# Batch-tile loading in the first pass: order of the opening loads and a two-part reload of the second tile

A Trainium2 kernel in raw Bass, reviewed for correctness before it was run.

## The reference

~~~python
import numpy as np
import jax
import jax.numpy as jnp
def _softmax(x, axis=-1):
    return jax.nn.softmax(x, axis=axis)
def _gelu(x):
    return jax.nn.gelu(x, approximate=True)
def _silu(x):
    return jax.nn.silu(x)
def _sigmoid(x):
    return jax.nn.sigmoid(x)
def _layernorm(x, axis=-1, eps=1e-05):
    m = jnp.mean(x, axis=axis, keepdims=True)
    v = jnp.var(x, axis=axis, keepdims=True)
    return (x - m) / jnp.sqrt(v + eps)
def _scatter_add(tgt, idx, src, axis=0):
    return tgt.at[idx].add(src)
def _segment_sum(src, seg, n):
    return jax.ops.segment_sum(src, seg, n)
kernel_name = 'mk_rec_standalone_d1_rec_r8_8d88cc'
def setup_inputs(seed: int=0):
    np.random.seed(seed)
    _w = jnp.asarray
    def _rec_inputs():
        import jax
        import jax.numpy as jnp
        _rk = jax.random.key(seed)
        r_x = -0.000125008 + 0.999885 * jax.random.normal(jax.random.fold_in(_rk, 1), (2048, 32, 64), jnp.float32)
        return r_x
    r_x = _rec_inputs()
    def _L0_rec_setup():
        import jax, jax.numpy as jnp
        import numpy as np
        B, N_FEAT, D = (2048, 32, 64)
        HID1, HID2, HOF = (1024, 512, 64)
        OUT = 1
        N_PAIRS = N_FEAT * (N_FEAT - 1) // 2
        EPS = 1e-05
        def _batchnorm(h, g, beta):
            m = jnp.mean(h, axis=0)
            v = jnp.var(h, axis=0)
            return g * (h - m) * jax.lax.rsqrt(v + EPS) + beta
        _IU, _JU = np.triu_indices(N_FEAT, k=1)
        key = jax.random.key(seed)
        ks = jax.random.split(key, 16)
        s = 0.02
        return {'x': jax.random.normal(ks[0], (B, N_FEAT, D), dtype=jnp.float32), 'W1': jax.random.normal(ks[1], (N_FEAT * D, HID1), dtype=jnp.float32) * s, 'b1': jnp.zeros((HID1,), jnp.float32), 'g1': jnp.ones((HID1,), jnp.float32), 'beta1': jnp.zeros((HID1,), jnp.float32), 'W2': jax.random.normal(ks[2], (HID1, HID2), dtype=jnp.float32) * s, 'b2': jnp.zeros((HID2,), jnp.float32), 'g2': jnp.ones((HID2,), jnp.float32), 'beta2': jnp.zeros((HID2,), jnp.float32), 'W3': jax.random.normal(ks[3], (HID2, HOF), dtype=jnp.float32) * s, 'b3': jnp.zeros((HOF,), jnp.float32), 'Wc': jax.random.normal(ks[4], (HOF + N_PAIRS, OUT), dtype=jnp.float32) * s, 'bc': jnp.zeros((OUT,), jnp.float32)}
    _L0_rec_all = _L0_rec_setup()
    _L0_rec_in = {k: v for k, v in _L0_rec_all.items() if k in ('W1', 'b1', 'g1', 'beta1', 'W2', 'b2', 'g2', 'beta2', 'W3', 'b3', 'Wc', 'bc')}
    del _L0_rec_all
    return {'r_x': r_x, 'L0_rec_W1': _L0_rec_in['W1'], 'L0_rec_b1': _L0_rec_in['b1'], 'L0_rec_g1': _L0_rec_in['g1'], 'L0_rec_beta1': _L0_rec_in['beta1'], 'L0_rec_W2': _L0_rec_in['W2'], 'L0_rec_b2': _L0_rec_in['b2'], 'L0_rec_g2': _L0_rec_in['g2'], 'L0_rec_beta2': _L0_rec_in['beta2'], 'L0_rec_W3': _L0_rec_in['W3'], 'L0_rec_b3': _L0_rec_in['b3'], 'L0_rec_Wc': _L0_rec_in['Wc'], 'L0_rec_bc': _L0_rec_in['bc']}
def reference(r_x, L0_rec_W1, L0_rec_b1, L0_rec_g1, L0_rec_beta1, L0_rec_W2, L0_rec_b2, L0_rec_g2, L0_rec_beta2, L0_rec_W3, L0_rec_b3, L0_rec_Wc, L0_rec_bc):
    import jax
    import jax.numpy as jnp
    def _L0_rec_ref(x, W1, b1, g1, beta1, W2, b2, g2, beta2, W3, b3, Wc, bc):
        import jax, jax.numpy as jnp
        import numpy as np
        B, N_FEAT, D = (2048, 32, 64)
        HID1, HID2, HOF = (1024, 512, 64)
        OUT = 1
        N_PAIRS = N_FEAT * (N_FEAT - 1) // 2
        EPS = 1e-05
        def _batchnorm(h, g, beta):
            m = jnp.mean(h, axis=0)
            v = jnp.var(h, axis=0)
            return g * (h - m) * jax.lax.rsqrt(v + EPS) + beta
        _IU, _JU = np.triu_indices(N_FEAT, k=1)
        gram = jnp.einsum('bnd,bmd->bnm', x, x)
        pairs = gram[:, _IU, _JU]
        flat = x.reshape(x.shape[0], -1)
        h = _batchnorm(jax.nn.relu(flat @ W1 + b1), g1, beta1)
        h = _batchnorm(jax.nn.relu(h @ W2 + b2), g2, beta2)
        hof = h @ W3 + b3
        inter = jnp.concatenate([hof, pairs], axis=1)
        return inter @ Wc + bc
    y = _L0_rec_ref(r_x, L0_rec_W1, L0_rec_b1, L0_rec_g1, L0_rec_beta1, L0_rec_W2, L0_rec_b2, L0_rec_g2, L0_rec_beta2, L0_rec_W3, L0_rec_b3, L0_rec_Wc, L0_rec_bc)
    return y
_drawn_inputs = setup_inputs
def setup_inputs(seed=0):
    import zlib
    import numpy as np
    out = dict(_drawn_inputs(seed))
    spreads = {'L0_rec_b1': (0.0, 2.0),
     'L0_rec_g1': (1.0, 0.6),
     'L0_rec_beta1': (0.0, 2.0),
     'L0_rec_b2': (0.0, 2.0),
     'L0_rec_g2': (1.0, 0.6),
     'L0_rec_beta2': (0.0, 0.8),
     'L0_rec_b3': (0.0, 2.0)}
    factors = {'L0_rec_W1': 2.777, 'L0_rec_W2': 2.77, 'L0_rec_W3': 2.716}
    for name, (base, spread) in spreads.items():
        noise = np.random.default_rng([zlib.crc32(name.encode()), seed]).standard_normal(out[name].shape)
        drawn = base * np.exp(spread * noise) if base else spread * noise
        out[name] = jnp.asarray(drawn.astype(out[name].dtype))
    for name, factor in factors.items():
        out[name] = (out[name] * factor).astype(out[name].dtype)
    return out
~~~

## The kernel before

This version passed the check below.

~~~python
import concourse.bass as bass
from concourse import mybir
from contextlib import ExitStack
FP32 = mybir.dt.float32
FP32R = mybir.dt.float32r
ALU = mybir.AluOpType
ACT = mybir.ActivationFunctionType
AX = mybir.AxisListType
P = 128
B, NF, D = 2048, 32, 64
F = NF * D
H1, H2, HO = 1024, 512, 64
EPS = 1e-5
NT = 512
TILES = B // NT
KT = F // P
DK = P // NF
HALF = H1 // 2
MT = HALF // P
K2 = H1 // P
M2 = H2 // P
XT_SLOTS = 8
HL_SLOTS = 4
W_STAGE = 4
PROD = 2
BLKS = NT // 32
HB = NT // 2
V_B = TILES + 1
V_END = V_B + TILES
LAG = HL_SLOTS
TURNED_EARLY = KT // 2
def build(nc, x, W1, b1, g1, beta1, W2, b2, g2, beta2, W3, b3, Wc, bc, out):
    ctx = ExitStack()
    with ctx:
        def sb(name, shape, dt=FP32):
            return ctx.enter_context(nc.sbuf_tensor(name, shape, dt))
        def sem(name):
            return ctx.enter_context(nc.semaphore(name))
        w_hl = sb("w_hl", [P, KT, 2, HALF], FP32R)
        x_hl = sb("x_hl", [P, HL_SLOTS, 2, NT], FP32R)
        xT = sb("xT", [P, XT_SLOTS, NT])
        x_raw = sb("x_raw", [P, BLKS, NT])
        h1 = sb("h1", [P, K2, TILES, NT])
        sum_in = sb("sum_in", [P, TILES, NT])
        pair_prod = sb("pair_prod", [P, PROD, NT])
        h2 = x_raw[:, :, :].rearrange("p (m n) c -> p m n c", m=M2)
        c1w2 = x_raw[:, 0, :]
        w2_raw = x_raw[:, 1:1 + K2, :]
        setup = h1[:, K2 - 2, :, :]
        ident = setup[:, 0, 0:P]
        c_full = setup[:, 0, P:2 * P].rearrange("p (j e) -> p j e", e=DK)
        ones = sb("ones", [P, P])
        c_raw = sb("c_raw", [P, NF])
        c_mask = sb("c_mask", [P, DK])
        c_hl = sb("c_hl", [P, 2, P], FP32R)
        NPAR = 3 * K2 + 3 * M2
        par_rows = setup[0:NPAR, 1, 0:P]
        par = sb("par", [P, NPAR])
        b1_c, g1_c, be1_c = (par[:, i * K2:(i + 1) * K2] for i in range(3))
        b2_c, g2_c, be2_c = (par[:, 3 * K2 + i * M2:3 * K2 + (i + 1) * M2] for i in range(3))
        w3 = xT[:, 0, 0:M2 * HO].rearrange("p (m h) -> p m h", m=M2)
        w3p = xT[:, 1, 0:M2 * HO].rearrange("p (m h) -> p m h", m=M2)
        wc_b, b3_b, b3p = (xT[:, 2, i * HO:(i + 1) * HO] for i in range(3))
        y_sb = xT[0:1, XT_SLOTS - TILES:, :]
        bc_b = sb("bc_b", [P, 1])
        w3c = sb("w3c", [P, M2])
        gw = sb("gw", [P, M2])
        bw = sb("bw", [P, M2])
        warm = sb("warm", [P, 1])
        k3 = sb("k3", [P, 1])
        kc = sb("kc", [P, 1])
        st1 = sb("st1", [P, K2, TILES, 6])
        st2 = sb("st2", [P, M2, TILES, 6])
        mv1 = sb("mv1", [P, K2, 2])
        mv2 = sb("mv2", [P, M2, 2])
        ve = sb("ve", [P, K2])
        sd = sb("sd", [P, K2])
        r0 = sb("r0", [P, K2])
        nt = sb("nt", [P, K2])
        a1 = sb("a1", [P, K2])
        c1 = sb("c1", [P, K2])
        b2f = sb("b2f", [P, M2])
        v2 = sb("v2", [P, M2])
        s2 = sb("s2", [P, M2])
        s2s = sb("s2s", [P, 1])
        ps = [ctx.enter_context(nc.psum_tensor(f"ps{i}", [P, NT], FP32)) for i in range(8)]
        ps_par = ps[7][:, 0:NPAR]
        ps_b2 = ps[7][:, 64:64 + M2]
        ps_y = [ps[4 + n][0:1, :] for n in range(TILES)]
        ps_k = ps[0][0:1, 0:1]
        x_first = sem("x_first")
        x_loaded = sem("x_loaded")
        w_loaded = [sem(f"w_loaded{k}") for k in range(KT)]
        w2_loaded = sem("w2_loaded")
        c_loaded = sem("c_loaded")
        par_loaded = sem("par_loaded")
        l3_loaded = sem("l3_loaded")
        y_stored = sem("y_stored")
        pool_set = sem("pool_set")
        par_turned = sem("par_turned")
        par_ready = sem("par_ready")
        c_split = sem("c_split")
        c_built = sem("c_built")
        turned = sem("turned")
        x_hi = sem("x_hi")
        x_lo = sem("x_lo")
        w_hi = sem("w_hi")
        w_lo = sem("w_lo")
        pe_steps = sem("pe_steps")
        m_done = sem("m_done")
        prod_done = sem("prod_done")
        sum_done = sem("sum_done")
        h1_ready = sem("h1_ready")
        st1_done = sem("st1_done")
        ve_ready = sem("ve_ready")
        sd_ready = sem("sd_ready")
        a1_ready = sem("a1_ready")
        w2_hi = sem("w2_hi")
        w2_lo = sem("w2_lo")
        c1w2_added = sem("c1w2_added")
        h_hi = sem("h_hi")
        h_lo = sem("h_lo")
        pe_steps2 = sem("pe_steps2")
        b2_done = sem("b2_done")
        b2_ready = sem("b2_ready")
        m2_done = sem("m2_done")
        h2_ready = sem("h2_ready")
        h2_added = sem("h2_added")
        v2_ready = sem("v2_ready")
        s2_ready = sem("s2_ready")
        k_done = sem("k_done")
        kc_ready = sem("kc_ready")
        y_done = sem("y_done")
        y_ready = sem("y_ready")
        dve_chain = sem("dve_chain")
        x_v = x.rearrange("(n j g) i d -> n j g (i d)", n=TILES, j=32)
        w1_v = W1.rearrange("(i t e) n -> t i e n", t=KT, e=DK)
        VE = [K2 // 2, K2 // 2] + [1] * M2
        AT_W2 = list(range(TURNED_EARLY + 1, KT, 2))
        def turned_slot(many, k):
            if many and k >= XT_SLOTS:
                return h1[:, MT + (k - XT_SLOTS) // TILES, (k - XT_SLOTS) % TILES, :]
            return xT[:, k % XT_SLOTS, :]
        def w_stage(s, k):
            return h1[:, k // TILES, k % TILES, :] if s == 0 else h1[:, K2 - 2, k % W_STAGE, :]
        def load_x(eng, n, quarters, done, groups=slice(0, BLKS)):
            for q in quarters:
                eng.dma_start(x_raw[32 * q:32 * q + 32, groups, :],
                              x_v[n, :, groups, q * NT:(q + 1) * NT]).then_inc(done, 16)
        def reload_x(eng, v, n, quarters):
            eng.wait_ge(turned, v * KT)
            load_x(eng, n, quarters, x_loaded)
        def row(tiles):
            return tiles.rearrange("p n c -> p (n c)")
        def by_rows(tile):
            return tile.rearrange("p (g j) -> p g j", j=32)
        block = ctx.enter_context(nc.Block())
        @block.sync
        def _(sp):
            def load_w1(s, k):
                if s:
                    sp.wait_ge(w_hi, KT + max(k - W_STAGE + 1, 0))
                    sp.wait_ge(w_lo, KT + max(k - W_STAGE + 1, 0))
                sp.dma_start(w_stage(s, k), w1_v[k, :, :, s * HALF:(s + 1) * HALF]).then_inc(w_loaded[k], 16)
            half1 = slice(BLKS // 2, BLKS)
            load_w1(0, 0)
            load_x(sp, 0, (0, 1), x_first, slice(0, BLKS // 2))
            for k in range(1, 4):
                load_w1(0, k)
            load_x(sp, 0, (0,), x_loaded, half1)
            load_w1(0, 4)
            load_x(sp, 0, (1,), x_loaded, half1)
            for k in range(5, KT):
                load_w1(0, k)
            for i, v in enumerate((b1, g1, beta1)):
                sp.dma_start(par_rows[i * K2:(i + 1) * K2, :],
                             v.rearrange("(m p) -> m p", p=P)).then_inc(par_loaded, 16)
            for i, v in enumerate((b2, g2, beta2)):
                sp.dma_start(par_rows[3 * K2 + i * M2:3 * K2 + (i + 1) * M2, :],
                             v.rearrange("(m p) -> m p", p=P)).then_inc(par_loaded, 16)
            sp.wait_ge(pool_set, 1)
            for i in range(NF - 1):
                at = HO + i * (2 * NF - i - 1) // 2
                src = Wc[at:at + NF - 1 - i, :].rearrange("a o -> o a").to_broadcast([DK, NF - 1 - i])
                sp.dma_start(c_raw[DK * i:DK * i + DK, i + 1:NF], src).then_inc(c_loaded, 16)
            with sp.Fori(1, TILES) as n:
                reload_x(sp, n + 1, n, (0, 1))
            reload_x(sp, V_B, 0, (0, 1))
            sp.wait_ge(c_split, 2)
            for k in range(KT):
                load_w1(1, k)
            with sp.Fori(1, TILES) as n:
                reload_x(sp, n + V_B, n, (0, 1))
            sp.wait_ge(turned, V_END * KT)
            sp.dma_start(w2_raw, W2.rearrange("(k p) n -> p k n", p=P)).then_inc(w2_loaded, 16)
            sp.wait_ge(x_lo, V_END * KT)
            sp.dma_start(w3, W3.rearrange("(m p) h -> p m h", p=P)).then_inc(l3_loaded, 16)
            sp.dma_start(wc_b, Wc[0:HO, :].rearrange("a o -> o a").to_broadcast([P, HO])).then_inc(l3_loaded, 16)
            sp.dma_start(b3_b, b3.rearrange("(o a) -> o a", o=1).to_broadcast([P, HO])).then_inc(l3_loaded, 16)
            sp.dma_start(bc_b[:, :], bc.rearrange("(o a) -> o a", o=1).to_broadcast([P, 1])).then_inc(l3_loaded, 16)
            sp.wait_ge(y_ready, TILES)
            sp.dma_start(out.rearrange("(o c) e -> o (c e)", o=1),
                         y_sb.rearrange("o n c -> o (n c)")).then_inc(y_stored, 16)
            sp.wait_ge(y_stored, 16)
        @block.gpsimd
        def _(pool):
            pool.memset(c_raw[:, :], 0.0).then_inc(pool_set, 1)
            pool.memset(ones[:, :], 1.0).then_inc(pool_set, 1)
            pool.memset(ident, 0.0).then_inc(pool_set, 1)
            pool.wait_ge(pool_set, 3)
            pool.affine_select(out=ident, in_=ident, compare_op=ALU.not_equal, fill=1.0, base=0,
                               pattern=[[-1, P]], channel_multiplier=1).then_inc(pool_set, 1)
            for s in range(2):
                for k in range(KT):
                    pool.wait_ge(w_loaded[k], 16 * (s + 1))
                    pool.wait_ge(w_hi, s * KT + k + 1)
                    if s:
                        pool.wait_ge(pe_steps, (V_B - 1) * KT + k + 1)
                    pool.tensor_tensor(w_hl[:, k, 1, :], w_stage(s, k),
                                       w_hl[:, k, 0, :].bitcast(FP32), ALU.subtract).then_inc(w_lo, 1)
        @block.scalar
        def _(act):
            load_x(act, 0, (2, 3), x_first, slice(0, BLKS // 2))
            act.wait_ge(pool_set, 2)
            act.copy(warm[:, :], ones[:, 0:1])
            def hi_of_w1(s, k):
                act.wait_ge(w_loaded[k], 16 * (s + 1))
                if s:
                    act.wait_ge(pe_steps, (V_B - 1) * KT + k + 1)
                act.copy(w_hl[:, k, 0, :], w_stage(s, k)).then_inc(w_hi, 1)
            def hi_of_x(v, k, many, cols=slice(0, NT), first=False):
                act.wait_ge(turned, v * KT + k + 1)
                if not (first and k < HL_SLOTS):
                    act.wait_ge(pe_steps, v * KT + k - HL_SLOTS + 1)
                act.copy(x_hl[:, k % HL_SLOTS, 0, cols], turned_slot(many, k)[:, cols]).then_inc(x_hi, 1)
            def relu1(s, v, n):
                for m in range(MT):
                    if m < MT - 1:
                        act.wait_ge(m_done, (v - 2) * (MT - 1) + m + 1)
                    else:
                        act.wait_ge(pe_steps, v * KT)
                    act.activation(h1[:, s * MT + m, n, :], ps[m][:, :], ACT.Relu,
                                   bias=b1_c[:, s * MT + m:s * MT + m + 1]).then_inc(h1_ready, 1)
            def root(n):
                act.wait_ge(ve_ready, n + 1)
                act.activation(sd[:, 0:VE[n]], ve[:, 0:VE[n]], ACT.Sqrt).then_inc(sd_ready, 1)
            def hi_of_w2(k):
                act.wait_ge(a1_ready, 1 + k // (K2 // 2))
                act.wait_ge(w2_loaded, 16)
                act.wait_ge(pe_steps, (V_END - 1) * KT + k + 1)
                act.activation(w_hl[:, k, 0, :], w2_raw[:, k, :], ACT.Copy, scale=a1[:, k:k + 1]).then_inc(w2_hi, 1)
            def hi_of_h1(n, k, first):
                if first:
                    act.wait_ge(pe_steps, (V_END - 1) * KT + K2 + k + 1)
                    if k >= K2 // 2:
                        act.wait_ge(h1_ready, 2 * TILES * MT)
                else:
                    act.wait_ge(pe_steps2, (n - 1) * K2 + k + 1)
                act.copy(w_hl[:, K2 + k, 0, :], h1[:, k, n, :]).then_inc(h_hi, 1)
            def relu2(n):
                for m in range(M2):
                    if m < M2 - 1:
                        act.wait_ge(m2_done, n * (M2 - 1) + m + 1)
                    else:
                        act.wait_ge(pe_steps2, (n + 1) * K2)
                    act.activation(h2[:, m, n, :], ps[m][:, :], ACT.Relu, bias=b2f[:, m:m + 1]).then_inc(h2_ready, 1)
            def tile1(s, v, n, n_next):
                many = s == 0
                for k in range(KT):
                    if k == HL_SLOTS - 1:
                        relu1(s, v, n - 1)
                    hi_of_x(v, k, many)
                    if k == TURNED_EARLY + 1 and n_next is not None:
                        reload_x(act, v + 1, n_next, (2, 3))
                    if n_next is None and k == TURNED_EARLY:
                        root(0)
                    if n_next is None and k in AT_W2:
                        hi_of_w2(AT_W2.index(k))
            for k in range(KT):
                hi_of_w1(0, k)
                if k == 0:
                    load_x(act, 0, (2, 3), x_loaded, slice(BLKS // 2, BLKS))
                hi_of_x(0, k, True, slice(0, HB), first=True)
            for k in range(KT):
                hi_of_x(1, k, True, slice(HB, NT))
                if k == TURNED_EARLY + 1:
                    reload_x(act, 2, 1, (2, 3))
                if k == KT - 2:
                    act.wait_ge(c_built, 1)
                    act.copy(c_hl[:, 0, :], c_full[:, :, :].rearrange("p j e -> p (j e)")).then_inc(c_split, 1)
            act.wait_ge(par_ready, 1)
            act.wait_ge(w_lo, KT)
            with act.Fori(1, TILES - 1) as n:
                tile1(0, n + 1, n, n + 1)
            tile1(0, V_B - 1, TILES - 1, 0)
            for k in range(KT):
                if k == HL_SLOTS - 1:
                    relu1(0, V_B, TILES - 1)
                hi_of_w1(1, k)
                hi_of_x(V_B, k, True)
                if k == TURNED_EARLY + 1:
                    reload_x(act, V_B + 1, 1, (2, 3))
            act.wait_ge(prod_done, TILES * KT - LAG + 1)
            act.wait_ge(w_lo, 2 * KT)
            with act.Fori(1, TILES - 1) as n:
                tile1(1, n + V_B, n, n + 1)
            tile1(1, V_END - 1, TILES - 1, None)
            for k in range(K2 // 2):
                hi_of_h1(0, k, True)
            relu1(1, V_END, TILES - 1)
            for k in range(K2 // 2, K2):
                hi_of_h1(0, k, True)
            root(1)
            for k in range(K2 // 2, K2):
                hi_of_w2(k)
            with act.Fori(1, TILES) as n:
                for k in range(K2):
                    if k == K2 - 1:
                        act.wait_ge(b2_ready, 1)
                        relu2(n - 1)
                    hi_of_h1(n, k, False)
            for m in range(M2):
                act.wait_ge(m2_done, (TILES - 1) * (M2 - 1) + m + 1)
                act.activation(h2[:, m, TILES - 1, :], ps[m][:, :], ACT.Relu, bias=b2f[:, m:m + 1]).then_inc(h2_ready, 1)
                root(2 + m)
            act.wait_ge(kc_ready, 1)
            for n in range(1, TILES, 2):
                act.wait_ge(y_done, n + 1)
                act.activation(y_sb[:, n, :].rearrange("o (j g) -> o g j", g=BLKS), by_rows(ps_y[n]), ACT.Identity,
                               bias=kc[0:1, 0:1]).then_inc(y_ready, 1)
        @block.tensor
        def _(pe):
            def three(acc, w_hi_ap, w_lo_ap, x_hi_ap, x_lo_ap, start, stop):
                pe.matmul(acc, w_hi_ap, x_hi_ap, start=start, stop=False)
                pe.matmul(acc, w_hi_ap, x_lo_ap, start=False, stop=False)
                return pe.matmul(acc, w_lo_ap, x_hi_ap, start=False, stop=stop)
            def tile1(s, v, pairs=None, cols=slice(0, NT), weights_new=False, reuse_banks=True):
                for k in range(KT):
                    hi, lo = x_hl[:, k % HL_SLOTS, 0, cols], x_hl[:, k % HL_SLOTS, 1, cols]
                    pe.wait_ge(x_hi, v * KT + k + 1)
                    pe.wait_ge(x_lo, v * KT + k + 1)
                    if weights_new:
                        pe.wait_ge(w_hi, s * KT + k + 1)
                        pe.wait_ge(w_lo, s * KT + k + 1)
                    for m in range(MT):
                        if k == 0 and reuse_banks:
                            pe.wait_ge(h1_ready, (v - 2) * MT + m + 1)
                        wc = slice(m * P, (m + 1) * P)
                        mm = three(ps[m][:, cols], w_hl[:, k, 0, wc], w_hl[:, k, 1, wc], hi, lo, k == 0, k == KT - 1)
                        if k == KT - 1 and m < MT - 1 and cols.stop == NT:
                            mm.then_inc(m_done, 1)
                    if pairs is not None:
                        if not isinstance(pairs, int) or pairs or k >= 2:
                            pe.wait_ge(prod_done, pairs * KT + k - 1)
                        elif k == 0:
                            pe.wait_ge(c_split, 2)
                        mm = three(ps[4 + k % 2][:, :], c_hl[:, 0, :], c_hl[:, 1, :], hi, lo, True, True)
                    mm.then_inc(pe_steps, 1)
            tile1(0, 0, cols=slice(0, HB), weights_new=True, reuse_banks=False)
            pe.wait_ge(pool_set, 4)
            pe.wait_ge(par_loaded, 96)
            pe.transpose(ps_par, par_rows, ident[0:NPAR, 0:NPAR]).then_inc(par_turned, 1)
            tile1(0, 1, cols=slice(HB, NT), reuse_banks=False)
            tile1(0, 2, pairs=0)
            with pe.Fori(2, TILES) as n:
                tile1(0, n + 1, pairs=n - 1)
            tile1(1, V_B, pairs=TILES - 1, weights_new=True)
            with pe.Fori(1, TILES) as n:
                tile1(1, n + V_B)
            def step2(n, k, first, m_from=0, m_to=M2):
                pe.wait_ge(h_hi, n * K2 + k + 1)
                pe.wait_ge(h_lo, n * K2 + k + 1)
                if first:
                    pe.wait_ge(w2_hi, k + 1)
                    pe.wait_ge(w2_lo, k + 1)
                for m in range(m_from, m_to):
                    if k == 0:
                        if first:
                            pe.wait_ge(h1_ready, (2 * TILES - 1) * MT + m + 1)
                        else:
                            pe.wait_ge(h2_ready, (n - 1) * M2 + m + 1)
                    cols = slice(m * P, (m + 1) * P)
                    mm = three(ps[m][:, :], w_hl[:, k, 0, cols], w_hl[:, k, 1, cols],
                               w_hl[:, K2 + k, 0, :], w_hl[:, K2 + k, 1, :], k == 0, k == K2 - 1)
                    if k == K2 - 1 and (m < M2 - 1 or m_from):
                        mm.then_inc(m2_done, 1)
                    elif m == M2 - 1 and not m_from:
                        mm.then_inc(pe_steps2, 1)
            for k in range(K2):
                step2(0, k, True)
                if k == K2 - 2:
                    pe.wait_ge(c1w2_added, K2)
                    for m in range(M2):
                        mm = pe.matmul(ps_b2[:, m:m + 1], c1w2[:, m * P:(m + 1) * P], ones[:, 0:1],
                                       start=True, stop=True)
                    mm.then_inc(b2_done, 1)
            with pe.Fori(1, TILES - 1) as n:
                for k in range(K2):
                    step2(n, k, False)
            for m in range(M2):
                for k in range(K2):
                    step2(TILES - 1, k, False, m, m + 1)
            for n in range(TILES):
                pe.wait_ge(h2_added, M2 - 2 + n + 1)
                pe.matmul(ps_y[n], ones[:, 0:1], sum_in[:, n, :], start=True, stop=False)
            pe.wait_ge(v2_ready, 1)
            for n in range(TILES):
                pe.matmul(ps_y[n], v2[:, M2 - 1:M2], h2[:, M2 - 1, n, :], start=False, stop=True).then_inc(y_done, 1)
                if n == 0:
                    pe.wait_ge(s2_ready, 1)
                    pe.matmul(ps_k, s2s[:, 0:1], ones[:, 0:1], start=True, stop=True).then_inc(k_done, 1)
        @block.vector
        def _(dve):
            chain = [0]
            def link(ins):
                chain[0] += 1
                ins.then_inc(dve_chain, 1)
                dve.wait_ge(dve_chain, chain[0])
            def build_c():
                dve.wait_ge(pool_set, 4)
                link(dve.tensor_reduce(c_mask[:, :], ident.rearrange("p (i e) -> p e i", e=DK), AX.X, ALU.max))
                dve.wait_ge(c_loaded, 16 * (NF - 1))
                for e in range(DK):
                    last = dve.tensor_scalar(c_full[:, :, e], c_raw[:, :], c_mask[:, e:e + 1], None, ALU.mult)
                last.then_inc(c_built, 1)
                dve.wait_ge(c_split, 1)
                dve.tensor_tensor(c_hl[:, 1, :], c_full[:, :, :].rearrange("p j e -> p (j e)"),
                                  c_hl[:, 0, :].bitcast(FP32), ALU.subtract).then_inc(c_split, 1)
            def turn(v, k, many, half=None, reused=True, pairs_prev=None):
                if k == 0:
                    if half == 0:
                        dve.wait_ge(x_first, 64)
                    else:
                        dve.wait_ge(x_loaded, v * 64)
                if not many and k >= XT_SLOTS:
                    dve.wait_ge(x_lo, v * KT + k - XT_SLOTS + 1)
                elif reused:
                    dve.wait_ge(x_lo, (v - 1) * KT + (k if many or pairs_prev is not None else k + XT_SLOTS) + 1)
                    if pairs_prev is not None:
                        dve.wait_ge(prod_done, pairs_prev * KT + k + 1)
                g = slice(0, BLKS) if half is None else slice(half * BLKS // 2, (half + 1) * BLKS // 2)
                cols = slice(g.start * 32, g.stop * 32)
                dve.transpose(turned_slot(many, k)[:, cols],
                              x_raw[:, g, :].rearrange("p b (i d) -> p b i d", d=D)[:, :, :, DK * k:DK * k + DK]
                              ).then_inc(turned, 1)
            def lo_of_x(v, k, many, cols, first):
                dve.wait_ge(x_hi, v * KT + k + 1)
                if not (first and k < HL_SLOTS):
                    dve.wait_ge(pe_steps, v * KT + k - HL_SLOTS + 1)
                dve.tensor_tensor(x_hl[:, k % HL_SLOTS, 1, cols], turned_slot(many, k)[:, cols],
                                  x_hl[:, k % HL_SLOTS, 0, cols].bitcast(FP32), ALU.subtract).then_inc(x_lo, 1)
            def product(v, n, pairs, k):
                first = isinstance(pairs, int) and pairs == 0
                dve.wait_ge(pe_steps, v * KT + k + 1)
                if k > PROD or (k and not first):
                    dve.wait_ge(sum_done, pairs * (KT - 1) + max(k - PROD, 0))
                dst = sum_in[:, n, :] if k == 0 else pair_prod[:, k % PROD, :]
                dve.tensor_tensor(dst, ps[4 + k % 2][:, :], turned_slot(True, k), ALU.mult).then_inc(prod_done, 1)
            def add_up(n, pairs, k):
                dve.wait_ge(prod_done, pairs * KT + k + 1)
                if k >= 2:
                    dve.wait_ge(sum_done, pairs * (KT - 1) + k - 1)
                dve.tensor_tensor(sum_in[:, n, :], sum_in[:, n, :], pair_prod[:, k % PROD, :],
                                  ALU.add).then_inc(sum_done, 1)
            def stats1(s, v, n, m):
                dve.wait_ge(h1_ready, (v - 2) * MT + m + 1)
                dve.bn_stats(st1[:, s * MT + m, n, :], h1[:, s * MT + m, n, :]).then_inc(st1_done, 1)
            def tile1(v, many, half=None, now=None, before=None, stats=None, many_next=True, last=False):
                cols = slice(0, NT) if half is None else slice(half * HB, (half + 1) * HB)
                for k in range(KT):
                    if k < LAG and before:
                        product(v - 1, *before, KT + k - LAG)
                    if k >= LAG and now:
                        product(v, *now, k - LAG)
                    lo_of_x(v, k, many, cols, half == 0)
                    for kk in (2 * k + 1, 2 * k + 2):
                        if kk < KT:
                            turn(v, kk, many, half, half is None, before and before[1])
                    if k == KT - 1 and not last:
                        if half == 0:
                            turn(1, 0, True, 1, False)
                        else:
                            turn(v + 1, 0, many_next, None, True, now and now[1])
                    if k <= LAG and before:
                        add_up(*before, KT + k - LAG - 1)
                    if k >= LAG + 2 and now:
                        add_up(*now, k - LAG - 1)
                    if stats and HL_SLOTS <= k < HL_SLOTS + MT:
                        stats1(stats[0], v, stats[1], k - HL_SLOTS)
                    if half == 1 and k == KT // 2:
                        dve.wait_ge(par_turned, 1)
                        dve.tensor_copy(par[:, :], ps_par).then_inc(par_ready, 1)
                    if half == 1 and k == KT - 2:
                        build_c()
                    if last and k < MT:
                        aggregate1(k)
                    if last and k == TURNED_EARLY:
                        fold_scale(g1_c, be1_c, mv1, a1, c1, 0, MT, 0).then_inc(a1_ready, 1)
                    if last and k in AT_W2:
                        lo_of_w2(AT_W2.index(k))
                        add_c1w2(AT_W2.index(k))
            def aggregate1(m):
                dve.wait_ge(st1_done, (m // MT + 1) * TILES * MT)
                link(dve.bn_aggr(mv1[:, m, :], st1[:, m, :, :].rearrange("p t s -> p (t s)")))
            def fold_scale(g, be, mv, a, c, lo, hi, batch):
                w = hi - lo
                dve.tensor_scalar(ve[:, 0:w], mv[:, lo:hi, 1], EPS, None, ALU.add).then_inc(ve_ready, 1)
                dve.wait_ge(sd_ready, batch + 1)
                link(dve.reciprocal(r0[:, 0:w], sd[:, 0:w]))
                link(dve.tensor_tensor(nt[:, 0:w], r0[:, 0:w], r0[:, 0:w], ALU.mult))
                link(dve.tensor_tensor(nt[:, 0:w], nt[:, 0:w], ve[:, 0:w], ALU.mult))
                link(dve.tensor_scalar(nt[:, 0:w], nt[:, 0:w], -0.5, 1.5, ALU.mult, ALU.add))
                link(dve.tensor_tensor(nt[:, 0:w], nt[:, 0:w], r0[:, 0:w], ALU.mult))
                link(dve.tensor_tensor(a[:, lo:hi], nt[:, 0:w], g[:, lo:hi], ALU.mult))
                link(dve.tensor_tensor(nt[:, 0:w], mv[:, lo:hi, 0], a[:, lo:hi], ALU.mult))
                return dve.tensor_tensor(c[:, lo:hi], be[:, lo:hi], nt[:, 0:w], ALU.subtract)
            def lo_of_w2(k):
                dve.wait_ge(w2_hi, k + 1)
                dve.scalar_tensor_tensor(w_hl[:, k, 1, :], w2_raw[:, k, :], a1[:, k:k + 1],
                                         w_hl[:, k, 0, :].bitcast(FP32), ALU.mult, ALU.subtract).then_inc(w2_lo, 1)
            def add_c1w2(k):
                if k == 0:
                    ins = dve.tensor_scalar(c1w2, w2_raw[:, 0, :], c1[:, 0:1], None, ALU.mult)
                else:
                    dve.wait_ge(c1w2_added, k)
                    ins = dve.scalar_tensor_tensor(c1w2, w2_raw[:, k, :], c1[:, k:k + 1], c1w2, ALU.mult, ALU.add)
                ins.then_inc(c1w2_added, 1)
            def lo_of_h1(n, k):
                dve.wait_ge(h_hi, n * K2 + k + 1)
                dve.tensor_tensor(w_hl[:, K2 + k, 1, :], h1[:, k, n, :], w_hl[:, K2 + k, 0, :].bitcast(FP32),
                                  ALU.subtract).then_inc(h_lo, 1)
            turn(0, 0, True, 0, False)
            tile1(0, True, half=0)
            tile1(1, True, half=1)
            tile1(2, True, now=(1, 0), stats=(0, 0))
            with dve.Fori(2, TILES) as n:
                tile1(n + 1, True, now=(n, n - 1), before=(n - 1, n - 2), stats=(0, n - 1))
            tile1(V_B, True, now=(0, TILES - 1), before=(TILES - 1, TILES - 2), stats=(0, TILES - 1), many_next=False)
            tile1(V_B + 1, False, before=(0, TILES - 1), stats=(1, 0), many_next=False)
            with dve.Fori(2, TILES - 1) as n:
                tile1(n + V_B, False, stats=(1, n - 1), many_next=False)
            tile1(V_END - 1, False, stats=(1, TILES - 2), last=True)
            for k in range(K2 // 2):
                lo_of_h1(0, k)
            for m in range(MT):
                stats1(1, V_END, TILES - 1, m)
            for m in range(MT, K2):
                aggregate1(m)
            fold_scale(g1_c, be1_c, mv1, a1, c1, MT, K2, 1).then_inc(a1_ready, 1)
            for k in range(K2 // 2, K2):
                lo_of_w2(k)
                lo_of_h1(0, k)
            for k in range(K2 // 2, K2):
                add_c1w2(k)
            dve.wait_ge(b2_done, 1)
            dve.tensor_tensor(b2f[:, :], ps_b2, b2_c, ALU.add).then_inc(b2_ready, 1)
            def stats2(n, m):
                dve.wait_ge(h2_ready, n * M2 + m + 1)
                return dve.bn_stats(st2[:, m, n, :], h2[:, m, n, :])
            with dve.Fori(1, TILES) as n:
                for k in range(K2 - 1):
                    lo_of_h1(n, k)
                for m in range(M2):
                    stats2(n - 1, m)
                lo_of_h1(n, K2 - 1)
            dve.wait_ge(l3_loaded, 64)
            wc_m = wc_b.rearrange("p (m h) -> p m h", m=1).to_broadcast([P, M2, HO])
            link(dve.tensor_tensor(w3p, w3, wc_m, ALU.mult))
            link(dve.tensor_reduce(w3c[:, :], w3p, AX.X, ALU.add))
            link(dve.tensor_tensor(b3p, b3_b, wc_b, ALU.mult))
            link(dve.tensor_reduce(k3[:, :], b3p, AX.X, ALU.add))
            link(dve.tensor_tensor(k3[:, :], k3[:, :], bc_b[:, :], ALU.add))
            link(dve.tensor_tensor(gw[:, :], g2_c, w3c[:, :], ALU.mult))
            link(dve.tensor_tensor(bw[:, :], be2_c, w3c[:, :], ALU.mult))
            for m in range(M2):
                link(stats2(TILES - 1, m))
                link(dve.bn_aggr(mv2[:, m, :], st2[:, m, :, :].rearrange("p t s -> p (t s)")))
                dve.tensor_scalar(ve[:, 0:1], mv2[:, m, 1:2], EPS, None, ALU.add).then_inc(ve_ready, 1)
                dve.wait_ge(sd_ready, 3 + m)
                link(dve.reciprocal(r0[:, 0:1], sd[:, 0:1]))
                link(dve.tensor_scalar(nt[:, 0:1], r0[:, 0:1], r0[:, 0:1], ve[:, 0:1], ALU.mult, ALU.mult))
                link(dve.tensor_scalar(nt[:, 0:1], nt[:, 0:1], -0.5, 1.5, ALU.mult, ALU.add))
                dve.tensor_scalar(v2[:, m:m + 1], nt[:, 0:1], r0[:, 0:1], gw[:, m:m + 1], ALU.mult,
                                  ALU.mult).then_inc(v2_ready if m == M2 - 1 else dve_chain, 1)
                if m == M2 - 1:
                    dve.wait_ge(v2_ready, 1)
                else:
                    chain[0] += 1
                    dve.wait_ge(dve_chain, chain[0])
                    for at in [slice(0, TILES)] if m < M2 - 2 else [slice(n, n + 1) for n in range(TILES)]:
                        if m and at.start == 0:
                            dve.wait_ge(h2_added, m)
                        dve.scalar_tensor_tensor(row(sum_in[:, at, :]), row(h2[:, m, at, :]), v2[:, m:m + 1],
                                                 row(sum_in[:, at, :]), ALU.mult, ALU.add).then_inc(h2_added, 1)
                link(dve.tensor_scalar(s2[:, m:m + 1], mv2[:, m, 0:1], v2[:, m:m + 1], bw[:, m:m + 1],
                                       ALU.mult, ALU.subtract))
            dve.tensor_reduce(s2s[:, :], s2[:, :], AX.X, ALU.add).then_inc(s2_ready, 1)
            dve.wait_ge(k_done, 1)
            dve.tensor_tensor(kc[0:1, :], k3[0:1, :], ps_k, ALU.subtract).then_inc(kc_ready, 1)
            dve.wait_ge(kc_ready, 1)
            for n in range(0, TILES, 2):
                dve.wait_ge(y_done, n + 1)
                dve.tensor_scalar(y_sb[:, n, :].rearrange("o (j g) -> o g j", g=BLKS), by_rows(ps_y[n]), kc[0:1, 0:1],
                                  None, ALU.add).then_inc(y_ready, 1)
_INS = ['r_x', 'L0_rec_W1', 'L0_rec_b1', 'L0_rec_g1', 'L0_rec_beta1', 'L0_rec_W2', 'L0_rec_b2', 'L0_rec_g2',
        'L0_rec_beta2', 'L0_rec_W3', 'L0_rec_b3', 'L0_rec_Wc', 'L0_rec_bc']
_OUTS = [((B, 1), 'float32')]
def kernel(**inputs):
    import numpy as _np
    import concourse.bacc as _bacc
    from concourse import mybir as _mybir
    from concourse.bass_utils import run_bass_kernel_spmd as _run
    nc = _bacc.Bacc("TRN2", target_bir_lowering=False, num_devices=1)
    arrays, args = {}, []
    for name in _INS:
        a = _np.ascontiguousarray(inputs[name])
        arrays[f"in_{name}_dram"] = a
        args.append(nc.dram_tensor(f"in_{name}_dram", a.shape, _mybir.dt.from_np(a.dtype), kind="ExternalInput").ap())
    for i, (shape, dtype) in enumerate(_OUTS):
        dt = _mybir.dt.from_np(_np.dtype(dtype))
        args.append(nc.dram_tensor(f"out_{i}_dram", shape, dt, kind="ExternalOutput").ap())
    build(nc, *args)
    r = _run(nc, [arrays], core_ids=[0])
    got = tuple(r.results[0][f"out_{i}_dram"] for i in range(len(_OUTS)))
    return got[0]
~~~

## The change

The first batch tile is already processed in two halves, so its first half of `x_raw` is free once that half has been transposed. The change uses this to fetch the second tile's first half during the second half-step instead of waiting for both halves to be turned, and it reuses `x_first` to count that early load. The second-half loads of tile 0 are also moved later, behind most of the W1 loads on the sync queue and to step 6 on the scalar queue, so that the weights needed first arrive sooner. From the third tile on, reloads stay whole.

~~~diff
--- before.py
+++ after.py
@@ -24,8 +24,9 @@
 W_STAGE = 4
 PROD = 2
 BLKS = NT // 32
 HB = NT // 2
+HALVES = (slice(0, BLKS // 2), slice(BLKS // 2, BLKS))
 V_B = TILES + 1
 V_END = V_B + TILES
 LAG = HL_SLOTS
 TURNED_EARLY = KT // 2
@@ -146,11 +147,11 @@
         def load_x(eng, n, quarters, done, groups=slice(0, BLKS)):
             for q in quarters:
                 eng.dma_start(x_raw[32 * q:32 * q + 32, groups, :],
                               x_v[n, :, groups, q * NT:(q + 1) * NT]).then_inc(done, 16)
-        def reload_x(eng, v, n, quarters):
+        def reload_x(eng, v, n, quarters, done=x_loaded, groups=slice(0, BLKS)):
             eng.wait_ge(turned, v * KT)
-            load_x(eng, n, quarters, x_loaded)
+            load_x(eng, n, quarters, done, groups)
         def row(tiles):
             return tiles.rearrange("p n c -> p (n c)")
         def by_rows(tile):
             return tile.rearrange("p (g j) -> p g j", j=32)
@@ -161,17 +162,14 @@
                 if s:
                     sp.wait_ge(w_hi, KT + max(k - W_STAGE + 1, 0))
                     sp.wait_ge(w_lo, KT + max(k - W_STAGE + 1, 0))
                 sp.dma_start(w_stage(s, k), w1_v[k, :, :, s * HALF:(s + 1) * HALF]).then_inc(w_loaded[k], 16)
-            half1 = slice(BLKS // 2, BLKS)
             load_w1(0, 0)
-            load_x(sp, 0, (0, 1), x_first, slice(0, BLKS // 2))
-            for k in range(1, 4):
+            load_x(sp, 0, (0, 1), x_first, HALVES[0])
+            for k in range(1, KT - 4):
                 load_w1(0, k)
-            load_x(sp, 0, (0,), x_loaded, half1)
-            load_w1(0, 4)
-            load_x(sp, 0, (1,), x_loaded, half1)
-            for k in range(5, KT):
+            load_x(sp, 0, (0, 1), x_loaded, HALVES[1])
+            for k in range(KT - 4, KT):
                 load_w1(0, k)
             for i, v in enumerate((b1, g1, beta1)):
                 sp.dma_start(par_rows[i * K2:(i + 1) * K2, :],
                              v.rearrange("(m p) -> m p", p=P)).then_inc(par_loaded, 16)
@@ -182,9 +180,11 @@
             for i in range(NF - 1):
                 at = HO + i * (2 * NF - i - 1) // 2
                 src = Wc[at:at + NF - 1 - i, :].rearrange("a o -> o a").to_broadcast([DK, NF - 1 - i])
                 sp.dma_start(c_raw[DK * i:DK * i + DK, i + 1:NF], src).then_inc(c_loaded, 16)
-            with sp.Fori(1, TILES) as n:
+            for half in range(2):
+                reload_x(sp, half + 1, 1, (0, 1), (x_first, x_loaded)[half], HALVES[half])
+            with sp.Fori(2, TILES) as n:
                 reload_x(sp, n + 1, n, (0, 1))
             reload_x(sp, V_B, 0, (0, 1))
             sp.wait_ge(c_split, 2)
             for k in range(KT):
@@ -219,9 +219,9 @@
                     pool.tensor_tensor(w_hl[:, k, 1, :], w_stage(s, k),
                                        w_hl[:, k, 0, :].bitcast(FP32), ALU.subtract).then_inc(w_lo, 1)
         @block.scalar
         def _(act):
-            load_x(act, 0, (2, 3), x_first, slice(0, BLKS // 2))
+            load_x(act, 0, (2, 3), x_first, HALVES[0])
             act.wait_ge(pool_set, 2)
             act.copy(warm[:, :], ones[:, 0:1])
             def hi_of_w1(s, k):
                 act.wait_ge(w_loaded[k], 16 * (s + 1))
@@ -277,15 +277,17 @@
                     if n_next is None and k in AT_W2:
                         hi_of_w2(AT_W2.index(k))
             for k in range(KT):
                 hi_of_w1(0, k)
-                if k == 0:
-                    load_x(act, 0, (2, 3), x_loaded, slice(BLKS // 2, BLKS))
+                if k == TURNED_EARLY - 2:
+                    load_x(act, 0, (2, 3), x_loaded, HALVES[1])
                 hi_of_x(0, k, True, slice(0, HB), first=True)
             for k in range(KT):
                 hi_of_x(1, k, True, slice(HB, NT))
+                if k == 0:
+                    reload_x(act, 1, 1, (2, 3), x_first, HALVES[0])
                 if k == TURNED_EARLY + 1:
-                    reload_x(act, 2, 1, (2, 3))
+                    reload_x(act, 2, 1, (2, 3), x_loaded, HALVES[1])
                 if k == KT - 2:
                     act.wait_ge(c_built, 1)
                     act.copy(c_hl[:, 0, :], c_full[:, :, :].rearrange("p j e -> p (j e)")).then_inc(c_split, 1)
             act.wait_ge(par_ready, 1)
@@ -431,8 +433,10 @@
                     if half == 0:
                         dve.wait_ge(x_first, 64)
                     else:
                         dve.wait_ge(x_loaded, v * 64)
+                        if isinstance(v, int) and v == 2:
+                            dve.wait_ge(x_first, 128)
                 if not many and k >= XT_SLOTS:
                     dve.wait_ge(x_lo, v * KT + k - XT_SLOTS + 1)
                 elif reused:
                     dve.wait_ge(x_lo, (v - 1) * KT + (k if many or pairs_prev is not None else k + XT_SLOTS) + 1)
~~~

## The check

The check is the build for the chip, then a run in the instruction-level simulator with its race detector on. The run must end, and the outputs must be finite and agree with the reference within bounds. The ways it can end:

A. it passes
B. a data race: two accesses to the same memory (SBUF, PSUM or DRAM) that nothing orders, a PSUM bank conflict among them
C. a semaphore race: a wait that different increments can meet, or an increment or clear that is not ordered with a wait and can change what the wait sees
D. deadlock or hang: instructions wait on each other for ever, whether the build finds the cycle, the simulator stops, or the run times out
E. NaN or inf turns up in an output or on the way
F. wrong values: finite, but they differ from the reference by more than the check allows
G. a read of memory that was never written or still holds another tile's data, or an access out of bounds
H. the build refuses the kernel: no space, an operand or instruction that the hardware rules do not allow, or a check of the builder such as low-precision accumulation
I. the chip stops the program with an error

## The review, before the run

Constants: KT = 16, TILES = 4, BLKS = 16, so each half is 8 groups. Step v=0 is tile 0 half 0, v=1 is tile 0 half 1, v=2 to 4 are tiles 1 to 3, and V_B = 5.

**Overwriting `x_raw` half 0 early (highest risk).** Both queues run `eng.wait_ge(turned, v * KT)` with v=1, so they wait for `turned` ≥ 16. Only DVE increments `turned`. Its program order places all sixteen `turn(0, k)` before `turn(1, 0)`, which sits at `k == KT - 1` of the half-0 step. The 16th increment is therefore the last read of groups 0 to 7 from tile 0. The `turn(1, k)` transposes running meanwhile read `g = slice(8, 16)`, and the DMA writes groups 0 to 7, so the byte ranges are disjoint. The earlier version already relied on the same separation the other way round. Safe.

**Overwriting half 1.** SP passes `half + 1 = 2` and ACT passes `v=2`; both wait for `turned` ≥ 32, when all half-1 transposes are complete. Safe.

**`x_first` counts.** SP and ACT each issue two initial half-0 DMAs, giving 64; `turn(0, 0)` waits for 64. The reload adds four more, giving 128. The added `dve.wait_ge(x_first, 128)` needs all eight. The later four cannot help meet the first wait: they are issued only after `turned` ≥ 16, which follows that wait on DVE. By the Trainium skill's DMA page, partial completions of DMAs sharing a semaphore can mislead a wait. Here every wait takes the full total of everything that can have been issued.

**`x_loaded` counts.** Tile 0 half 1 brings 64 (`turn(1, 0)` waits for `1 * 64`). Tile 1 half 1 brings 128 (`turn(2, 0)` waits for `2 * 64`). Each later step adds four DMAs and matches `v * 64`. The v=3 reload waits for `turned` ≥ 48, after the wait for 128. No off-by-one.

**Is the new DVE wait reached?** `turn(2, 0)` is traced from `tile1(1, True, half=1)` at its last k, through `turn(v + 1, 0, many_next, None, ...)`. There v is the Python integer 2, so the `isinstance` branch fires. Inside `dve.Fori(2, TILES)` the first v is 3, so no symbolic trip needs the branch. Both halves of tile 1 are covered before its first transpose.

**Trip coverage.** SP now handles tile 1 outside the loop and `sp.Fori(2, TILES)` covers tiles 2 and 3 with v=3 and 4, then V_B. ACT's `tile1(0, n + 1, n, n + 1)` for n=1, 2 reloads v=3 and 4, and the following call reloads v=5. The partition quarters agree and no tile is loaded twice for the first pass.

**Deadlock.** SP has no wait before `pool_set`, so moving the half-1 load behind W1 chunks 1 to 11 blocks nothing. ACT issues its half-1 load at k=6 of v=0; reaching it needs only half-0 data and W1 chunks 0 to 6. DVE first needs it at the end of v=0. ACT's early reload at v=1, k=0 waits for 16 after `hi_of_x` has already waited for 17. Its wait for 32 at k=9 needs DVE through step 7 only, because two slots are turned per step. SP issues the `c_raw` loads before either new wait, so `build_c` at step 14 is fed.

**Other storage.** W1 staging with s=0 uses `h1` blocks 0 to 3, turned slots use blocks 4 and 5, and setup uses block 6; none changes. `h2`, `c1w2` and `w2_raw` alias `x_raw` only after `V_END * KT` turns. The x slot waits on `x_lo` and all PSUM use are untouched.

**Shapes and numerics.** The half-tile reload has the same [32, 8, 512] shape as the initial half load, with n=1. The default `done=x_loaded` is bound after the semaphore exists. Arithmetic is unchanged.

Least trusted place: the pair of waits in `turn` for v=2, the only link between the early half-0 reload and its reader. It holds.

Chances: A 94%, B 2%, C 1%, D 1%, E 0%, F 1%, G 0.5%, H 0.5%, I 0%.
Forecast: A.

## The result

The version passed the check.

## Which parts matter

Each of these was run through the same check:

- the change without its part at lines 286 to 435 (from `if k == TURNED_EARLY + 1:`) of the kernel before: passed the check

## Why

The riskiest act is refilling groups 0 to 7 of `x_raw` while tile 0's second half is still being transposed. `eng.wait_ge(turned, v * KT)` with v=1 waits for 16. DVE alone increments `turned`. Its sixteen `turn(0, k)` come first in its code, before `turn(1, 0, True, 1, False)` at the last k of the half-0 step. So at 16 every read of tile 0's first half is done, and the `turn(1, k)` still running read groups 8 to 15. A wait below 16 would have let the DMA overwrite groups still to be transposed. Groups 8 to 15 are refilled after `turned` ≥ 32, when `turn(1, 15)` has finished.

The counts close as well. `x_first` gets four DMAs of 16 at the start, which `dve.wait_ge(x_first, 64)` needs in full, and four more for tile 1, which `dve.wait_ge(x_first, 128)` needs in full. The later four are issued only after `turned` ≥ 16, hence after the first wait was met. `x_loaded` gets 64 for tile 0's second half and 64 for tile 1's, and `turn(2, 0)` waits for `2 * 64`. Had the half-0 reload signalled `x_loaded` and the wait on `x_first` for 128 been left out, `x_loaded` would have run 64 ahead and the wait at v=2 could have been met too early; with that wait kept, `x_first` would have stayed at 64 and DVE would have waited for ever (neither was run).

The new wait is really emitted. `turn(2, 0)` is traced from `tile1(1, True, half=1)`, where v is a Python integer, so `isinstance(v, int) and v == 2` holds. The loops `sp.Fori(2, TILES)` and `dve.Fori(2, TILES)` never handle that step.

Nothing waits in a circle. In DVE's code `build_c()` at step 14 stands before `turn(2, 0)` at step 15. SP issues all `c_raw` loads ahead of its first wait on `turned`. ACT's wait for 32 stands at k=9, and DVE reaches 32 in its step 7. SP's moved half-1 load stands behind W1 loads that wait for nothing when s is 0.

The run with a part left out bears on the new wait. By its line numbers the part covers the scalar queue's edits in its second loop and the wait for 128 in `turn`. Without it, ACT reloads quarters 2 and 3 whole onto `x_loaded`, which still reaches 128, while SP still loads its first half onto `x_first` and nothing waits for those increments. That also passed. What remains is that SP's half-1 DMA, whose completion DVE awaits, is issued behind its half-0 DMA on the same queue. So the wait for 128 is sound by count, but the check does not show that it is needed.

Not settled: whether the detector counts same-queue DMA order as an ordering or simply raised nothing here; what happens with only the wait removed and both early reloads kept (not run); whether the change saves time (not run).

## On a chip

The Trainium skill's DMA page says that DMAs on one queue are not ordered as to completion and that the full semaphore count is the ordering to rely on, so on a chip the wait for 128 should stay even though a version without it passed here. The kernel as changed awaits full counts on both semaphores; no chip run and no timing is shown.

## The review in hindsight

The forecast was right. What decided it was the count of sixteen `turn(0, k)` ahead of `turn(1, 0)`, together with the check that every wait takes the full total of what can have been issued and that v=2 reaches the `isinstance` branch as a Python integer.

One phrase holds but does not tell its two waits apart. The review calls the pair of waits "the only link between the early half-0 reload and its reader". The run without the wait on `x_first` for 128 passed with SP's half-0 reload and the wait on `x_loaded` still in place. The code shows a weaker relation the review did not weigh: SP issues its half-1 reload behind the half-0 one on the same queue, and DVE awaits the half-1 completion. That relation may be why this check did not object in the run without that wait. The forecast does not depend on the phrase.

## What to carry to other kernels

When a buffer is refilled in parts, check for each part that its refill waits for the last read of that part, and that the reader waits for the full count on every semaphore the parts signal. When a trip is peeled out of a hardware loop, check that a branch on a Python integer is traced for that trip and that the loop's bounds drop it. A pass with a DMA wait removed does not make the wait spare: by the Trainium skill's DMA page, sharing a queue is no substitute for the earlier DMA's own completion semaphore.
